# A change to a kernel

A Trainium2 kernel in raw Bass. Each change is traced through the code before it is run; then its result is given, and at the end why.

## The inputs

From the reference program:

~~~python
kernel_name = 'mk_prb_d1_jaxref_r8_5c19c8'
_drawn_inputs = setup_inputs
def setup_inputs(seed: int=0):
    np.random.seed(seed)
    _w = jnp.asarray
    def _L0_attn_setup():
        import jax, jax.numpy as jnp
        import numpy as np
        D_MODEL = 256
        N_HEADS = 16
        HEAD_DIM = D_MODEL // N_HEADS
        B, T = (2, 256)
        key = jax.random.key(seed)
        ks = jax.random.split(key, 9)
        s = 0.02
        x = jax.random.normal(ks[0], (B, T, D_MODEL), dtype=jnp.float32)
        Wq = jax.random.normal(ks[1], (N_HEADS, D_MODEL, HEAD_DIM), dtype=jnp.float32) * s
        bq = jax.random.normal(ks[2], (N_HEADS, HEAD_DIM), dtype=jnp.float32) * s
        Wk = jax.random.normal(ks[3], (N_HEADS, D_MODEL, HEAD_DIM), dtype=jnp.float32) * s
        bk = jax.random.normal(ks[4], (N_HEADS, HEAD_DIM), dtype=jnp.float32) * s
        Wv = jax.random.normal(ks[5], (N_HEADS, D_MODEL, HEAD_DIM), dtype=jnp.float32) * s
        bv = jax.random.normal(ks[6], (N_HEADS, HEAD_DIM), dtype=jnp.float32) * s
        Wo = jax.random.normal(ks[7], (D_MODEL, D_MODEL), dtype=jnp.float32) * s
        bo = jax.random.normal(ks[8], (D_MODEL,), dtype=jnp.float32) * s
        return {'x': x, 'Wq': Wq, 'bq': bq, 'Wk': Wk, 'bk': bk, 'Wv': Wv, 'bv': bv, 'Wo': Wo, 'bo': bo}
    _L0_attn_in = _L0_attn_setup()
    def _L0_ffn_setup():
        import jax, jax.numpy as jnp
        import numpy as np
        NUM_EXPERTS = 8
        TOP_K = 2
        HIDDEN = 256
        INTER = 256
        SWIGLU_LIMIT = 7.0
        BATCH, SEQ = (4, 256)
        key = jax.random.key(seed)
        k0, k1, k2, k3, k4 = jax.random.split(key, 5)
        x = jax.random.normal(k0, (BATCH, SEQ, HIDDEN), jnp.float32)
        Wr = jax.random.normal(k1, (HIDDEN, NUM_EXPERTS), jnp.float32) * 0.02
        Wg = jax.random.normal(k2, (NUM_EXPERTS, HIDDEN, INTER), jnp.float32) * 0.02
        Wu = jax.random.normal(k3, (NUM_EXPERTS, HIDDEN, INTER), jnp.float32) * 0.02
        Wd = jax.random.normal(k4, (NUM_EXPERTS, INTER, HIDDEN), jnp.float32) * 0.02
        return {'hidden_states': x, 'Wr': Wr, 'Wg': Wg, 'Wu': Wu, 'Wd': Wd}
    _L0_ffn_in = _L0_ffn_setup()
    _d = {'L0_attn_x': _L0_attn_in['x'], 'L0_attn_Wq': _L0_attn_in['Wq'], 'L0_attn_bq': _L0_attn_in['bq'], 'L0_attn_Wk': _L0_attn_in['Wk'], 'L0_attn_bk': _L0_attn_in['bk'], 'L0_attn_Wv': _L0_attn_in['Wv'], 'L0_attn_bv': _L0_attn_in['bv'], 'L0_attn_Wo': _L0_attn_in['Wo'], 'L0_attn_bo': _L0_attn_in['bo'], 'L0_ffn_Wr': _L0_ffn_in['Wr'], 'L0_ffn_Wg': _L0_ffn_in['Wg'], 'L0_ffn_Wu': _L0_ffn_in['Wu'], 'L0_ffn_Wd': _L0_ffn_in['Wd']}
    _x0 = _d['L0_attn_x']
    _d['L0_attn_x'] = jax.random.normal(jax.random.fold_in(jax.random.key(seed), 1), (2, 1024, 256), dtype=_x0.dtype)
    del _x0
    return _d
def setup_inputs(seed=0):
    import zlib
    import numpy as np
    out = dict(_drawn_inputs(seed))
    spreads = {}
    factors = {'L0_attn_Wq': 8.0,
     'L0_attn_bq': 8.0,
     'L0_attn_Wk': 8.0,
     'L0_attn_bk': 64.0,
     'L0_attn_Wv': 6.421,
     'L0_attn_bv': 8.0,
     'L0_attn_Wo': 5.035,
     'L0_attn_bo': 9.348,
     'L0_ffn_Wr': 5.46,
     'L0_ffn_Wg': 4.738,
     'L0_ffn_Wu': 4.684,
     'L0_ffn_Wd': 4.687}
    for name, (base, spread) in spreads.items():
        noise = np.random.default_rng([zlib.crc32(name.encode()), seed]).standard_normal(out[name].shape)
        drawn = base * np.exp(spread * noise) if base else spread * noise
        out[name] = jnp.asarray(drawn.astype(out[name].dtype))
    for name, factor in factors.items():
        out[name] = (out[name] * factor).astype(out[name].dtype)
    return out
~~~

## The kernel

This version passes the check below. Parts that the changes do not touch are left out, as marked.

~~~python
from contextlib import ExitStack
import concourse.bass as bass
import numpy as np
from concourse import mybir
F32 = mybir.dt.float32
BF16 = mybir.dt.bfloat16
I32 = mybir.dt.int32
U32 = mybir.dt.uint32
ALU = mybir.AluOpType
ACT = mybir.ActivationFunctionType
AX = mybir.AxisListType
P = 128
B, T, D = 2, 1024, 256
H, HD = 16, 16
E, F = 8, 256
N = B * T
NT = N // P
TB = T // P
DC = D // P
# ... lines 20 to 24 left out
UH = 4
G = H // UH
UNITS = B * G
PARTS = 3
RUNS = ((0, 0, 0, 3), (3 * HD, 1, 0, 2), (5 * HD, 2, 0, 1))
PACKS = 2 * len(RUNS)
MAXROW = 6 * HD
KROWS = MAXROW + PARTS
SLOTS = 2
RING = 4
VISIT = 2
VW = HD + 1
VROW = H * VW + 32 - VW
STEPS = [(c, j) for c in range(T // BANK) for j in range((c + 1) * BANK // P)]
NS = len(STEPS)
HALF = TB // 2
CHUNKS = [(h, i, s) for c in range(2) for h in range(UH) for i in range(HALF * c, HALF * (c + 1))
          for s in range(i * P // BANK + 1)]
NCH = len(CHUNKS)
EARLY = sum(i < HALF for _, i, _ in CHUNKS)
# ... lines 45 to 48 left out
LATE = NT - 4
MAX_TILES = 2 * N // P + E - 1
# ... lines 51 to 61 left out
DIAG = [sum(diagonal(m) for m in range(n)) for n in range(NS + 1)]
def masked_before(g):
    return DIAG[NS] * (g // NS) + DIAG[g % NS]
def pv_counted(g):
    return sum(not last_of_half(m % NS) for m in range(VISIT - 1, g + 1, VISIT))
def visit_of(g):
    return g // VISIT * VISIT + VISIT - 1
def chunk_width(m):
    _, i, s = CHUNKS[m]
    return min(P * (i + 1) - BANK * s, BANK)
def on_diagonal(m):
    _, i, s = CHUNKS[m]
    return s == i * P // BANK
def qk_tile(k):
    return k // 8, k // 4 % 2, k % 2, k // 2 % 2
def stored(k, part):
    return part if qk_tile(k)[2] else PARTS - 1 - part
def packs_landed(u, half):
    return PACKS * (2 * (u // SLOTS) + half + 1)
def neg_of(u, c):
    return min(c, 1) if u == 0 else u + 1
def negs_landed(x):
    u = NEGS[x][0]
    return PARTS * sum(v % SLOTS == u % SLOTS for v, _, _ in NEGS[:x + 1])
HAND = 50
LAG = {"PE": 205, "ACT": 170, "DVE": 140, "POOL": 150, "SP": 50}
ROOM = {"nat": 3, "s": 3, "y": 2, "qk": 2, "v": 2}
class Planner:
# ... lines 90 to 100 stand in the diff
        for key, job in self.jobs.items():
            for before in job[1]:
                follow[before].append(key)
        ready = {}
        open_ = {}
        for key, left in waiting.items():
            if not left:
                open_.setdefault(key[0], {})[key] = 0
        engines = sorted({key[0] for key in self.jobs})
        free_at = dict.fromkeys(engines, 0)
        banks = [0] * BANKS
        holder = {}
        held = {}
# ... lines 114 to 119 stand in the diff
            for engine in engines:
# ... lines 121 to 127 stand in the diff
                        if not room or held.get(kind, 0) >= ROOM.get(kind, BANKS):
                            continue
                        if kind != "y" and len(room) == 1 and not held.get("y"):
                            continue
                        at = max(at, min(room))
                    at = max(at, now)
                    due += STAY * (engine == "PE" and own != mode)
                    if pick is None or (at, due) < pick[:2]:
                        pick = (at, due, key)
                if pick and (best is None or pick < best):
                    best = pick
# ... lines 139 to 145 stand in the diff
                held[takes[0]] = held.get(takes[0], 0) + 1
                bank_of[takes] = bank
            if engine == "PE":
                at += SWITCH.get((mode, own), 20)
# ... lines 150 to 155 stand in the diff
            if frees:
                banks[holder.pop(frees)] = end + lag
                held[frees[0]] -= 1
            for later in follow[key]:
                same = later[0] == engine and later[1][0] == stage[0]
                ready[later] = max(ready.get(later, 0), end if same else end + lag)
# ... lines 162 to 173 stand in the diff
    def pe(stage, ns, after=(), due=0, takes=None, mode="f", lag=None):
        job("PE", stage, ns, after, due, takes, None, mode, lag)
    a0, a1 = PACE["attention"]
    m0, m1 = PACE["experts"]
    weight = [step_span(n)[1] + 100 for n in range(NS)]
    due_at = [a0 + (a1 - a0) * (u * sum(weight) + sum(weight[:n])) / (UNITS * sum(weight))
              for u in range(UNITS) for n in range(NS)] + [a1]
    nat_weight = [chunk_width(m) + 150 for m in range(NCH)]
    def nat_due(u, m):
        if u == 0:
            return 5000 if m < EARLY else 30000 + 400 * (m - EARLY)
        begin, end = due_at[NS * (u - 1)], due_at[NS * u]
# ... lines 186 to 198 stand in the diff
    for k in range(QKS):
# ... lines 200 to 206 stand in the diff
        job("DVE", ("resid", k), 662, [("ACT", ("hi", k))] + ([("POOL", ("lo", k - 2))] if k >= 2 else []), due=due,
            frees=("qk", k))
# ... lines 209 to 215 stand in the diff
           due=due, takes=("v", t))
        job("ACT", ("v", t), 325, [("PE", ("v", t))], due=due, frees=("v", t))
        if t == 0:
            job("DVE", ("v_ones",), 530, due=25)
    def dve(stage, ns, after, due, frees=None):
        job("DVE", stage, ns, after, due, frees=frees)
    dve(("top",), 1200, [("ACT", ("v", NT - 1))], 20000)
    dve(("topi",), 2300, [("DVE", ("top",))], 20001)
    job("ACT", ("gates",), 216, [("DVE", ("topi",))], 20001)
    dve(("hot",), 1000, [("DVE", ("topi",))], 20002)
    pe(("route",), 1400, [("DVE", ("hot",))], 100, takes=("route",), mode="b")
    dve(("place",), 2900, [("PE", ("route",))], 20003, frees=("route",))
    for k in range(2):
        dve(("rows", k), 2150, [("DVE", ("place",))], 20004)
        dve(("tiles", k), 1900, [("DVE", ("place",))], 20004)
    pe(("list",), 2600, [("DVE", ("rows", 1)), ("DVE", ("tiles", 1))], 100, takes=("list",), mode="b")
# ... lines 232 to 256 stand in the diff
            after = [("SP", ("load", u, int(u > 0 or m >= EARLY)))]
            pe(("nat", u, m), width / 2.4 + 2, after, due, ("nat", u, m), "b")
            dve(("max", u, m), width * 1.04 + 72, [("PE", ("nat", u, m))], due, ("nat", u, m))
    for x, (u, c0, c1) in enumerate(NEGS):
        due = nat_due(u, 0)
        m = NCH - 1 if c1 == 2 else EARLY - 1
# ... lines 263 to 269 stand in the diff
        due, width = due_at[g], step_span(n)[1]
        for h in range(UH):
            pe(("s", g, h), width / 2.4 + 2, [("SP", ("neg", neg_of(u, c))), ("SP", ("ones",))], due, ("s", g, h), "b")
            after = [("PE", ("s", g, h))]
# ... lines 274 to 280 stand in the diff
        if g % VISIT < VISIT - 1:
            continue
        after = [("POOL", ("mask", m)) if diagonal(m % NS) else ("ACT", ("exp", m, UH - 1)) for m in range(g - VISIT + 1, g + 1)]
        after += [("ACT", ("v", TB * (u // G + 1) - 1))] if n < VISIT and u % G == 0 else []
        work = sum(step_span(m % NS)[1] for m in range(g - VISIT + 1, g + 1)) * 4 / 2.4
        pe(("pv", g), work, after, due_at[g + 1] - 100, ("y", u, c) if j < VISIT else None, "c")
        if last_of_half(n):
            due = due_at[g + 1]
            before = (u, 0) if c else (u - 1, 1)
            after = [("PE", ("pv", g))] + ([("PE", ("y_t", *before))] if g >= HALF else [])
            job("ACT", ("y", u, c), 465, after, due - 1000, frees=("y", u, c))
            pe(("y_t", u, c), 450, [("ACT", ("y", u, c))], due, ("y_t", u, c))
            after = [("PE", ("y_t", u, c))]
            if u == 0:
                after += [("DVE", ("list",))]
            if u == G:
                after += [("PE", ("proj_t", HALF * c + HALF - 1))]
            dve(("norm", u, c), 626, after, due, ("y_t", u, c))
            if u % G == G - 1:
                for t in range(TB * (u // G) + HALF * c, TB * (u // G) + HALF * (c + 1)):
                    pdue = due + 4000 * (t % HALF) if t < LATE else due
                    pe(("proj_t", t), 220, [("DVE", ("norm", u, c))], pdue, ("proj_t", t))
                    after = [("PE", ("proj_t", t)), ("PE", ("proj", t - 2)) if t >= 2 else ("PE", ("bias",))]
                    job("ACT", ("yt", t), 252, after, pdue, frees=("proj_t", t))
                    pe(("proj", t), 853, [("ACT", ("yt", t))], pdue, ("proj", t))
                    after = [("PE", ("proj", t)), ("POOL", ("residual", t))]
# ... lines 307 to 327 stand in the diff
    for t in range(NT):
# ... lines 329 to 338 stand in the diff
FIRST_OF = {"qk1": "qk", "gu1": "gu"}
def fill_of(stage):
    kind = stage[0]
    if kind == "pv":
        g = stage[1]
        u, n = divmod(g, NS)
        return ("y", u, STEPS[n][0]) if STEPS[n][1] < VISIT else None
    fill = (FIRST_OF.get(kind, kind), *stage[1:])
    return fill if fill in BANK_OF else None
FILL_AT = {}
for _stage in ORDER["PE"]:
    _fill = fill_of(_stage)
    if _fill:
        FILL_AT[_fill] = (BANK_OF[_fill], sum(bank == BANK_OF[_fill] for bank, _ in FILL_AT.values()))
def build(nc, x_d, wqk_d, wvr_d, bqk_d, bv_d, wo_d, bo_d, wgu_d, wd_d, out_d):
    with ExitStack() as ctx:
        def sb(name, shape, dt=F32):
            return ctx.enter_context(nc.sbuf_tensor(name, shape, dt))
        def sem(name):
            return ctx.enter_context(nc.semaphore(name))
        xn_d = nc.dram_tensor("xn_rows", [N, D], F32).ap()
        qk_d = nc.dram_tensor("qk_parts", [2, 2, PARTS, HD, H // 2, N], BF16).ap()
        z_d = nc.dram_tensor("expert_rows", [2 * N, D], F32).ap()
        x = sb("x", [P, NT, D])
        xnt_moe = sb("xnt", [P, DC, N])
        wqk = sb("wqk", [P, 2, DC, H * HD])
        wvr = sb("wvr", [P, DC, H * HD + E])
        wo = sb("wo", [P, DC, D])
        bqk = sb("bqk", [P, 2, 2])
        bv = sb("bv", [P, DC])
        bo = sb("bo", [P, D])
# ... lines 370 to 374 left out
        stage = sb("stage", [P, 2, PARTS, T], BF16)
# ... lines 376 to 380 left out
        xn = probs[:, 0:2, :, :].rearrange("p a h n -> p (a h n)").rearrange("p (t d) -> p t d", d=D)
# ... lines 382 to 395 left out
        ones = sb("ones", [P, P], BF16)
# ... lines 397 to 430 left out
        wgu = sb("wgu", [P, E * DC * 2 * F])
        wd = xnt_moe[:, :, :].rearrange("p c n -> p (c n)")
        xg = sb("xg", [P, 2, D])
        xgt = sb("xgt", [P, 2, DC, P])
        tanh = sb("tanh", [P, 2, F])
        tile_bufs = sb("tile_bufs", [P, 3, 2, D])
        hid = tile_bufs[:, 0, :, :]
        hidt = tile_bufs[:, 1, :, :].rearrange("p r (c t) -> p r c t", c=DC)
        yo = tile_bufs[:, 2, :, :]
        z = stage[:, :, :, :].rearrange("p a b t -> p (a b t)").bitcast(F32).rearrange("p (r k d) -> p r k d", k=2, d=D)
# ... lines 441 to 447 left out
        wqk_in = sem("wqk_in")
        wvr_in = sem("wvr_in")
        wo_in = sem("wo_in")
        wgu_in = sem("wgu_in")
        wd_in = sem("wd_in")
        consts = sem("consts")
        const_step = sem("const_step")
        v_ones = sem("v_ones")
# ... lines 456 to 458 left out
        xn_ready = sem("xn_ready")
        xn_out = sem("xn_out")
        qk_hi = sem("qk_hi")
        qk_mid = sem("qk_mid")
        qk_lo = sem("qk_lo")
        qk_out = [sem(f"qk_out{i}") for i in range(2)]
        bias_wide = sem("bias_wide")
        residual_ready = sem("residual_ready")
        pack_in = [sem(f"pack_in{i}") for i in range(SLOTS)]
        ones_in = sem("ones_in")
        neg_step = sem("neg_step")
        neg_cols = sem("neg_cols")
        neg_in = [sem(f"neg_in{i}") for i in range(SLOTS)]
        probs_masked = sem("probs_masked")
        pv_done = sem("pv_done")
        y_raw = sem("y_raw")
# ... lines 475 to 494 left out
        def wait_room(pe, stage):
            bank, n = FILL_AT[stage]
# ... lines 497 to 499 left out
        def wait_filled(eng, stage):
            bank, n = FILL_AT[stage]
            eng.wait_ge(filled[bank], n + 1)
            return bank
        def wait_freed(eng, stage):
            bank, n = FILL_AT[stage]
# ... lines 506 to 513 left out
        def walk(engine, stages):
            for kind, *args in ORDER[engine]:
                stages[kind](*args)
        def span_rows(q):
            return slice(4 * q, 4 * q + 4)
        block = ctx.enter_context(nc.Block())
        @block.sync
        def _(sp):
            def load_x(q):
                sp.dma_start(x[:, span_rows(q), :],
                             x_d[P * 4 * q:P * 4 * (q + 1), :].rearrange("(t p) d -> p t d", p=P)).then_inc(x_in[q], 16)
            def spread_ones():
                sp.wait_ge(consts, 2)
# ... lines 527 to 536 stand in the diff
                for part in range(PARTS):
                    cols = slice(T * b + BANK * n, T * b + BANK * (n + 1))
                    sp.dma_start(qk_d[:, grp, part, :, :, cols].rearrange("o d h t -> (d h) o t"),
                                 stage[:, w % 2, part, :].rearrange("p (o t) -> p o t", o=2)).then_inc(qk_out[w % 2], 16)
            def load_half(u, c):
                b, g = divmod(u, G)
                grp, h0 = divmod(UH * g, H // 2)
                sp.wait_ge(qk_out[c], 16 * PARTS * (2 * b + grp + 1))
                for row, *first, length in RUNS:
                    for op, pack in enumerate((packq, packk)):
                        src = qk_d[op, grp, first[op]:first[op] + length, :, h0:h0 + UH, T * b + BANK * c:T * b + BANK * (c + 1)]
                        sp.dma_start(pack[row:row + HD * length, u % SLOTS, c, :, :],
                                     src.rearrange("r d h t -> (r d) h t")).then_inc(pack_in[u % SLOTS], 16)
            def load(u, half):
                if u >= SLOTS:
                    wait_filled(sp, ("s", NS * (u - SLOTS + 1) - 1, UH - 1))
                if u:
                    load_half(u, 0)
                load_half(u, half)
            def neg_rows(k):
                u, c0, c1 = NEGS[k]
                wait_freed(sp, ("neg", k))
                for part in range(PARTS):
                    dst = packq[MAXROW + part:MAXROW + part + 1, u % SLOTS, c0:c1, :, :]
# ... lines 561 to 574 stand in the diff
                        sp.wait_ge(scatter_out[s], 16 * len(range(s, MAX_TILES, 2)))
                    for s in qk_out:
                        sp.wait_ge(s, 16 * PARTS * QKS // 4)
                if t >= ZS:
                    sp.wait_ge(summed, t - ZS + 1)
                sp.dma_start(z[:, t % ZS, :, :],
                             z_d[2 * P * t:2 * P * (t + 1), :].rearrange("(p k) d -> p k d", k=2)).then_inc(z_in[t % ZS], 16)
            def store_out(t):
                if t < LATE:
                    sp.wait_ge(summed, t + 1)
# ... lines 585 to 592 stand in the diff
            steps = [0]
            def chain(ins):
                ins.then_inc(const_step, 1)
                steps[0] += 1
                pool.wait_ge(const_step, steps[0])
            def identities():
                pool.memset(neghalf[:, :], -0.5)
                chain(pool.memset(ident[:, :], 0.0))
                chain(pool.affine_select(out=ident[:, :], in_=ident[:, :], compare_op=ALU.not_equal, fill=1.0, base=0,
                                         pattern=[[-1, P]], channel_multiplier=1))
                chain(pool.tensor_copy(identb[:, :], ident[:, :]))
            def mask_and_ones():
                chain(pool.memset(maskrow[:, :], 0.0))
# ... lines 606 to 608 left out
                chain(pool.memset(ones_row, 1.0))
            def counters():
                chain(pool.memset(lower[:, :], 0.0))
# ... lines 612 to 614 left out
                pool.memset(ones[:, :], 1.0)
                for to, pattern, base, step in ((iota8, [[1, E]], 0, 0), (iota128, [[P, NT]], 0, 0),
# ... lines 617 to 620 left out
                chain(ins)
# ... lines 622 to 624 left out
            def inverse_deviation(q):
                pool.wait_ge(var_ready, q + 1)
                pool.tensor_tensor(rstd[:, span_rows(q)], vareps[:, span_rows(q)], neghalf[:, :], ALU.pow)\
                    .then_inc(rstd_ready, 1)
            def qk_lo_part(k):
# ... lines 630 to 632 left out
                pool.tensor_tensor(stage[:, w % 2, stored(k, 2), cols], resid[:, k % 2, :], stage[:, w % 2, stored(k, 1), cols],
                                   ALU.subtract).then_inc(qk_lo, 1)
            def add_bias_to_x(t):
                wait_freed(pool, ("bias",))
                pool.wait_ge(xn_ready, NT)
                pool.tensor_tensor(x[:, t, :], x[:, t, :], bo[:, :], ALU.add).then_inc(residual_ready, 1)
            def gather(i):
                if i == 0:
                    pool.wait_ge(token_ready, 1)
                    pool.wait_ge(xn_out, 16 * 4)
                if i >= 2:
                    wait_filled(pool, ("x", i - 2))
                pool.indirect_dma_start(out=xg[:, i % 2, :], out_offset=None, in_=xn_d,
# ... lines 646 to 653 left out
                wait_freed(pool, ("s", g, UH - 1))
                cols = probs[:, g % RING, :, 0:P]
                pool.affine_select(out=cols, in_=cols, compare_op=ALU.is_ge, fill=0.0, base=0,
                                   pattern=[[0, UH], [1, P]], channel_multiplier=-1).then_inc(probs_masked, 1)
            walk("POOL", {"const": constants, "rstd": inverse_deviation, "lo": qk_lo_part, "residual": add_bias_to_x,
# ... lines 659 to 664 stand in the diff
            def qk_hi_part(k):
                _, grp, op, n = qk_tile(k)
                w = k // 2
                if k == 0:
                    act.wait_ge(wqk_in, 32)
                bank = wait_filled(act, ("qk", k))
                if w >= 2:
                    act.wait_ge(qk_out[w % 2], 16 * PARTS * (w // 2))
                act.activation(stage[:, w % 2, stored(k, 0), BANK * op:BANK * (op + 1)], psum[:, bank, :], ACT.Identity,
                               bias=bqk[:, op, grp:grp + 1], scale=1.0).then_inc(qk_hi, 1)
            def qk_mid_part(k):
                wait_freed(act, ("qk", k))
                cols = slice(BANK * (k % 2), BANK * (k % 2 + 1))
                act.copy(stage[:, k // 2 % 2, stored(k, 1), cols], resid[:, k % 2, :]).then_inc(qk_mid, 1)
            def copy_v(t):
                if t == 0:
                    act.wait_ge(v_ones, 1)
# ... lines 682 to 684 left out
                act.copy(lg[:, t, :], psum[:, bank, H * HD:H * HD + E]).then_inc(freed[bank], 1)
            def gates():
                act.wait_ge(gate_logit, 1)
                act.activation(eg[:, :], dl[:, :], ACT.Exp).then_inc(gate_exp, 1)
            def exps(g, h):
                _, width = step_span(g % NS)
                bank = wait_filled(act, ("s", g, h))
                if g == 0 and h == 0:
                    act.wait_ge(xn_out, 16 * 4)
                    wait_filled(act, ("xnt", 3, DC - 1))
# ... lines 695 to 705 left out
            def copy_yt(t):
                bank = wait_filled(act, ("proj_t", t))
                wait_filled(act, ("proj", t - 2) if t >= 2 else ("bias",))
                act.copy(yt[:, t % 2, :, :], psum[:, bank, 0:D].rearrange("p (a t) -> p a t", a=DC)).then_inc(freed[bank], 1)
            def copy_xgt(i):
                bank = wait_filled(act, ("x", i))
                if i >= 2:
                    wait_filled(act, ("gu", i - 2))
                act.copy(xgt[:, i % 2, :, :], psum[:, bank, 0:D].rearrange("p (c t) -> p c t", c=DC)).then_inc(freed[bank], 1)
            def silu_gate(i):
                bank = wait_filled(act, ("gu", i))
                if i >= 2:
                    wait_freed(act, ("gu", i - 2))
                act.activation(tanh[:, i % 2, :], psum[:, bank, 0:F], ACT.Tanh, scale=0.5).then_inc(tanh_ready, 1)
            def copy_hidt(i):
                bank = wait_filled(act, ("h", i))
                if i >= 2:
                    wait_filled(act, ("d", i - 2))
                act.copy(hidt[:, i % 2, :, :], psum[:, bank, 0:F].rearrange("p (c t) -> p c t", c=DC)).then_inc(freed[bank], 1)
            def copy_yo(i):
                bank = wait_filled(act, ("d", i))
# ... lines 727 to 739 stand in the diff
            count = {}
            def chain(s, ins):
                ins.then_inc(s, 1)
                count[s.name] = count.get(s.name, 0) + 1
                dve.wait_ge(s, count[s.name])
            def variance(q):
# ... lines 746 to 748 left out
                chain(ln_step, ins)
                for t in range(4 * q, 4 * q + 4):
                    ins = dve.bn_aggr(mv[:, t, :], stats[:, t, :])
                chain(ln_step, ins)
                dve.tensor_scalar(vareps[:, span_rows(q)], mv[:, span_rows(q), 1], EPS, None, ALU.add).then_inc(var_ready, 1)
            def normalise_rows(q):
                dve.wait_ge(rstd_ready, q + 1)
                for t in range(4 * q, 4 * q + 4):
                    dve.tensor_scalar(xn[:, t, :], x[:, t, :], mv[:, t, 0:1], rstd[:, t:t + 1], ALU.subtract, ALU.mult)\
                       .then_inc(xn_ready, 1)
            def qk_resid_part(k):
                _, grp, op, n = qk_tile(k)
                bank, _ = FILL_AT[("qk", k)]
# ... lines 762 to 764 left out
                dve.scalar_tensor_tensor(resid[:, k % 2, :], psum[:, bank, :], bqk[:, op, grp:grp + 1],
                                         stage[:, k // 2 % 2, stored(k, 0), BANK * op:BANK * (op + 1)], ALU.add, ALU.subtract)\
                   .then_inc(freed[bank], 1)
            def ones_beside_v():
                dve.memset(v[:, :, 0:H * VW].rearrange("p t (h w) -> p t h w", w=VW)[:, :, :, HD:VW], 1.0)
                dve.memset(v[:, :, H * VW:VROW], 1.0).then_inc(v_ones, 1)
            def widen_v_bias():
                dve.wait_ge(wvr_in, 32)
                dve.tensor_copy(yt[:, 0, :, :], bv[:, :].unsqueeze(2).to_broadcast([P, DC, P])).then_inc(bias_wide, 1)
            def add_bias():
                bank = wait_filled(dve, ("bias",))
                dve.wait_ge(wo_in, 32)
                dve.tensor_tensor(bo[:, :], psum[:, bank, 0:D], bo[:, :], ALU.add).then_inc(freed[bank], 1)
# ... lines 778 to 791 left out
            def negate_max(k):
# ... lines 793 to 797 left out
                if k:
                    wait_filled(dve, ("neg", k - 1))
# ... lines 800 to 805 left out
            def copy_neg(k):
                bank = wait_filled(dve, ("neg", k))
                if k:
                    u = NEGS[k - 1][0]
                    dve.wait_ge(neg_in[u % SLOTS], 16 * negs_landed(k - 1))
# ... lines 811 to 821 left out
            def add_experts(t):
                dve.wait_ge(z_in[t % ZS], 16 * (t // ZS + 1))
                if t < LATE:
                    wait_freed(dve, ("proj", t))
# ... lines 826 to 831 left out
            def add_projection(t):
                bank = wait_filled(dve, ("proj", t))
# ... lines 834 to 837 left out
                dve.tensor_tensor(x[:, t, :], psum[:, bank, 0:D], x[:, t, :], ALU.add).then_inc(freed[bank], 1)
# ... lines 839 to 849 left out
            def one_hot():
                chain(route_step, dve.tensor_copy(topf[:, :, :], topi[:, :, 0:2]))
                dve.wait_ge(consts, 3)
                for k in range(2):
                    ins = dve.tensor_tensor(hot[:, k, :, :], iota8[:, :].unsqueeze(1).to_broadcast([P, NT, E]),
# ... lines 855 to 857 left out
            def place_slots():
# ... lines 859 to 868 left out
                for k in range(2):
                    ins = dve.tensor_tensor(prod[:, k, :, :], hot[:, k, :, :], place[:, :, :], ALU.mult)
# ... lines 871 to 888 left out
            def tile_experts():
# ... lines 890 to 893 left out
                dve.tensor_scalar(eid[:, :], eidf[:, :], float(E - 1), None, ALU.min).then_inc(eid_ready, 1)
            def list_slots():
                bank = wait_filled(dve, ("list",))
# ... lines 897 to 902 left out
                wait_freed(dve, ("list",))
# ... lines 904 to 910 left out
            def hidden(i):
                bank, _ = FILL_AT[("gu", i)]
# ... lines 913 to 921 left out
                         "experts": tile_experts, "list": list_slots, "gates": gate_values, "widen": widen_v_bias,
# ... lines 923 to 925 left out
        def _(pe):
            expert = {}
            def transpose_xn(q, c):
                if q == 0 and c == 0:
                    pe.wait_ge(consts, 1)
                bank, full = wait_room(pe, ("xnt", q, c))
                pe.wait_ge(xn_ready, 4 * q + 4)
# ... lines 933 to 935 left out
            def qk_product(k, c):
                b, grp, op, n = qk_tile(k)
                bank, _ = FILL_AT[("qk", k)]
# ... lines 939 to 941 left out
            def project_qk_first(k):
                b, grp, op, n = qk_tile(k)
                if k == 0:
                    pe.wait_ge(wqk_in, 32)
                if grp == op == 0:
                    for c in range(DC):
                        wait_freed(pe, ("xnt", 2 * b + n, c))
                wait_room(pe, ("qk", k))
                qk_product(k, 0)
            def project_qk(k):
                qk_product(k, 1).then_inc(filled[FILL_AT[("qk", k)][0]], 1)
            def project_v(t):
                if t == 0:
                    pe.wait_ge(wvr_in, 32)
                if t % 4 == 0:
                    for c in range(DC):
                        wait_freed(pe, ("xnt", t // 4, c))
                bank, full = wait_room(pe, ("v", t))
                for c in range(DC):
                    ins = pe.matmul(psum[:, bank, 0:H * HD + E], xnt_moe[:, c, P * t:P * (t + 1)], wvr[:, c, :],
                                    start=c == 0, stop=c == DC - 1)
                ins.then_inc(full, 1)
            def route():
# ... lines 965 to 967 left out
                for t in range(NT - 1):
                    left = NT - 1 - t
                    pe.matmul(psum[:, bank, E * (t + 1):P].rearrange("p (t e) -> p t e", e=E), ones[:, :],
                              hots[:, t:t + 1, :].to_broadcast([P, left, E]), start=False, stop=t == NT - 2,
                              skip_group_check=True)
                for t in range(NT):
                    ins = pe.matmul(psum[:, bank, P:P + E], ones[:, :], hots[:, t, :], start=False, stop=t == NT - 1,
                                    skip_group_check=True)
                ins.then_inc(full, 1)
            def list_tokens():
                pe.wait_ge(rows_ready, 2)
                pe.wait_ge(digits_ready, 2)
                bank, full = wait_room(pe, ("list",))
# ... lines 981 to 985 left out
            def project_bias():
                pe.wait_ge(bias_wide, 1)
                pe.wait_ge(wo_in, 32)
                bank, full = wait_room(pe, ("bias",))
                for c in range(DC):
                    ins = pe.matmul(psum[:, bank, 0:D], yt[:, 0, c, :], wo[:, c, :], start=c == 0, stop=c == DC - 1)
                ins.then_inc(full, 1)
            def natural(u, m):
                h, i, s = CHUNKS[m]
                width = chunk_width(m)
                if m in (0, EARLY):
                    pe.wait_ge(pack_in[u % SLOTS], 16 * packs_landed(u, int(u > 0 or m > 0)))
                bank, full = wait_room(pe, ("nat", u, m))
                pe.matmul(psum[:, bank, 0:width], packq[0:MAXROW, u % SLOTS, i // HALF, h, P * (i % HALF):P * (i % HALF + 1)],
                          packk[0:MAXROW, u % SLOTS, s, h, 0:width], start=True, stop=True).then_inc(full, 1)
            def transpose_neg(k):
                pe.wait_ge(neg_cols, k + 1)
                bank, full = wait_room(pe, ("neg", k))
                pe.transpose(psum[0:96, bank, 0:P // 2].bitcast(BF16), negm[:, :, :, :, :].rearrange("p a c h i -> p (a c h i)"),
                             identb[:, :]).then_inc(full, 1)
            def scores(g, h):
# ... lines 1007 to 1011 left out
                if j == 0 and h == 0:
                    pe.wait_ge(neg_in[u % SLOTS], 16 * negs_landed(neg_of(u, c)))
                bank, full = wait_room(pe, ("s", g, h))
                pe.matmul(psum[:, bank, 0:width], packk[0:KROWS, u % SLOTS, j // HALF, h, P * (j % HALF):P * (j % HALF + 1)],
                          packq[0:KROWS, u % SLOTS, c, h, t0 - BANK * c:t0 - BANK * c + width], start=True, stop=True)\
                  .then_inc(full, 1)
            def weigh_v(g):
# ... lines 1019 to 1027 left out
                for m in range(g - VISIT + 1, g + 1):
                    j = STEPS[m % NS][1]
                    t0, width = step_span(m % NS)
                    for h in range(UH):
                        at = VW * (UH * gr + h)
# ... lines 1033 to 1049 left out
            def project(t):
                if t == 0:
                    pe.wait_ge(wo_in, 32)
                wait_freed(pe, ("proj_t", t))
                bank, full = wait_room(pe, ("proj", t))
# ... lines 1055 to 1063 left out
            def gu_product(i, c):
                bank, _ = FILL_AT[("gu", i)]
# ... lines 1066 to 1068 left out
            def gate_up_first(i):
                if i == 0:
                    pe.wait_ge(eid_ready, 1)
                    pe.wait_ge(wgu_in, 16 * 8)
                expert[i] = pe.value_load(eid[0:1, i:i + 1], min_val=0, max_val=E - 1)
                wait_freed(pe, ("x", i))
                wait_room(pe, ("gu", i))
                gu_product(i, 0)
            def gate_up(i):
                gu_product(i, 1).then_inc(filled[FILL_AT[("gu", i)][0]], 1)
            def transpose_hidden(i):
                wait_freed(pe, ("gu", i))
# ... lines 1081 to 1084 left out
            def down(i):
                if i == 0:
                    pe.wait_ge(wd_in, 16 * 8)
# ... lines 1088 to 1101 left out
def kernel(**inputs):
# ... lines 1103 to 1111 left out
    def experts(w):
# ... lines 1113 to 1115 left out
        "wqk": np.stack([chunked(groups(a["L0_attn_Wq"])), chunked(groups(a["L0_attn_Wk"]))], axis=1),
        "wvr": chunked(np.concatenate([heads(a["L0_attn_Wv"]), a["L0_ffn_Wr"]], axis=1)),
        "bqk": np.stack([groups(a["L0_attn_bq"]).reshape(2, P).T, groups(a["L0_attn_bk"]).reshape(2, P).T], axis=1),
# ... lines 1119 to 1132 left out
~~~

## The check

Each version is built for the chip and then run in the instruction-level simulator with its race detector on. The run must end, and the outputs must be finite and agree with the reference within bounds. A version can fail by a data race, a semaphore race, a deadlock, NaN or inf, wrong values, a read of memory that it has not written, or a refusal by the build. The simulator fills memory that was never written with NaN and refuses most reads of bytes that still belong to an earlier tile.

## Change 1, to the kernel above

~~~diff
--- before.py
+++ after.py
@@ -90,11 +90,11 @@
     def __init__(self):
         self.jobs = {}
         self.last = {}
-    def job(self, engine, stage, ns, after=(), due=0, takes=None, frees=None, mode="", lag=None):
+    def job(self, engine, stage, ns, after=(), due=0, takes=None, frees=None, mode="", lag=None, size=0):
         lag = LAG[engine] if lag is None else lag
         chain = self.last.get((engine, stage[0]))
         self.last[engine, stage[0]] = (engine, stage)
-        self.jobs[engine, stage] = (ns, [*after, *([chain] if chain else [])], due, takes, frees, mode, lag)
+        self.jobs[engine, stage] = (ns, [*after, *([chain] if chain else [])], due, takes, frees, mode, lag, size)
     def run(self):
         waiting = {key: set(job[1]) for key, job in self.jobs.items()}
         follow = {key: [] for key in self.jobs}
@@ -114,6 +114,7 @@
         mode = ""
         order = {engine: [] for engine in engines}
         bank_of = {}
+        queue = {}
         self.start = {}
         for _ in range(len(self.jobs)):
             best = None
@@ -121,7 +122,7 @@
                 pick = None
                 now = free_at[engine]
                 for key, at in open_.get(engine, {}).items():
-                    ns, _, due, takes, frees, own, _ = self.jobs[key]
+                    ns, _, due, takes, frees, own, _, _ = self.jobs[key]
                     if takes:
                         room = [t for b, t in enumerate(banks) if b not in holder.values()]
                         kind = takes[0]
@@ -139,7 +140,7 @@
             assert best, ("stuck", [k for e in open_.values() for k in e][:20])
             at, _, key = best
             engine, stage = key
-            ns, _, _, takes, frees, own, lag = self.jobs[key]
+            ns, _, _, takes, frees, own, lag, size = self.jobs[key]
             if takes:
                 bank = min((b for b in range(BANKS) if b not in holder.values()), key=lambda b: banks[b])
                 holder[takes] = bank
@@ -150,6 +151,9 @@
                 mode = own
             end = at + ns
             free_at[engine] = end
+            if size:
+                queue[engine] = max(queue.get(engine, 0), at + 300) + size / RATE
+                lag = max(queue[engine] - end, 0) + lag
             self.start[key] = at
             order[engine].append(stage)
             del open_[engine][key]
@@ -162,12 +166,13 @@
                 waiting[later].discard(key)
                 if not waiting[later]:
                     open_.setdefault(later[0], {})[later] = ready[later]
-        self.end = max(self.start[key] + self.jobs[key][0] + self.jobs[key][6] for key in self.jobs)
+        self.end = max(self.start[key] + self.jobs[key][0] for key in self.jobs)
         return order, bank_of
 SWITCH = {("b", "b"): 5, ("f", "f"): 15, ("b", "f"): 95, ("f", "b"): 20, ("b", "c"): 105, ("f", "c"): 105,
           ("c", "b"): 110, ("c", "f"): 120}
 STAY = 4000
-PACE = dict(attention=(40000, 415000), experts=(85000, 395000))
+RATE = 220
+PACE = dict(attention=(40000, 415000), experts=(85000, 375000))
 def make_plan():
     p = Planner()
     job = p.job
@@ -186,13 +191,14 @@
         return begin + (end - begin) * 0.9 * sum(nat_weight[:m]) / sum(nat_weight)
     for n, (ns, due) in enumerate(((1100, -30), (2000, 30), (1800, 31))):
         job("POOL", ("const", n), ns, due=due)
-    job("SP", ("ones",), 500, [("POOL", ("const", 1))], due=2000, lag=3000)
+    job("SP", ("ones",), 500, [("POOL", ("const", 1))], due=2000, lag=2000, size=73728)
+    job("ACT", ("weights",), 3200, due=-50, lag=2000, size=1.2e6)
     for q in range(4):
-        job("SP", ("x", q), 450, lag=5000 + 1500 * q, due=-10)
+        job("SP", ("x", q), 500, lag=2000, due=-10, size=524288)
         job("DVE", ("stats", q), 1900, [("SP", ("x", q))], due=10 * q)
         job("POOL", ("rstd", q), 960, [("DVE", ("stats", q))], due=-20)
         job("DVE", ("ln", q), 1280, [("POOL", ("rstd", q))], due=10 * q - 5)
-        job("SP", ("ln", q), 450, [("DVE", ("ln", q))], due=2000 + q, lag=5000)
+        job("ACT", ("ln", q), 420, [("DVE", ("ln", q))], due=2000 + q, lag=2000, size=524288)
         for c in range(DC):
             pe(("xnt", q, c), 436, [("DVE", ("ln", q))], due=10 * q, takes=("xnt", q, c))
             job("ACT", ("xnt", q, c), 478, [("PE", ("xnt", q, c))], due=10 * q, frees=("xnt", q, c))
@@ -200,7 +206,7 @@
         b, grp, op, n = qk_tile(k)
         w = k // 2
         due = 10 * n + 6 + op if k < 4 else 15000 + 1500 * (k - 4)
-        after = [("ACT", ("xnt", 2 * b + n, c)) for c in range(DC)]
+        after = [("ACT", ("xnt", 2 * b + n, c)) for c in range(DC)] + [("ACT", ("weights",))]
         pe(("qk1", k), 853, after, due=due, takes=("qk", k))
         pe(("qk2", k), 853, [("PE", ("qk1", k))], due=due - 1)
         job("ACT", ("hi", k), 570, [("PE", ("qk2", k))] + ([("SP", ("store", w - 2))] if w >= 2 else []), due=due)
@@ -209,7 +215,7 @@
         job("ACT", ("mid", k), 524, [("DVE", ("resid", k))], due=due)
         job("POOL", ("lo", k), 1175, [("ACT", ("mid", k))], due=due)
         if op:
-            job("SP", ("store", w), 1350, [("POOL", ("lo", k))], due=due, lag=2500)
+            job("SP", ("store", w), 1500, [("POOL", ("lo", k))], due=due, lag=2000, size=786432)
     for t in range(NT):
         due = 10000 + 600 * t
         pe(("v", t), 884, [("ACT", ("xnt", t // 4, c)) for c in range(DC)] + ([("DVE", ("v_ones",))] if t == 0 else []),
@@ -232,25 +238,25 @@
     dve(("experts",), 1300, [("DVE", ("tiles", 1))], 20005)
     dve(("list",), 1300, [("PE", ("list",))], 20006, frees=("list",))
     dve(("gates",), 750, [("ACT", ("gates",))], 30000)
-    dve(("widen",), 228, [("DVE", ("v_ones",))], 12000)
+    dve(("widen",), 228, [("DVE", ("v_ones",)), ("DVE", ("ln", 3)), ("ACT", ("weights",))], 12000)
     pe(("bias",), 853, [("DVE", ("widen",))], 30000, takes=("bias",))
     dve(("bias",), 425, [("PE", ("bias",))], 30000, frees=("bias",))
     for t in range(NT):
         job("POOL", ("residual", t), 700, [("DVE", ("bias",)), ("DVE", ("ln", 3))], 45000 + 1000 * t)
     for e in range(8):
-        job("SP", ("wgu", e), 450, [("SP", ("ln", 3))], 40000 + 3000 * e, lag=4000)
+        job("ACT", ("wgu", e), 450, [("ACT", ("ln", 3))], 25000 + 2500 * e, lag=2000, size=524288)
     for e in range(8):
         q = e % 4
         after = [("PE", ("qk2", 8 * (q // 2) + 4 + 2 * (q % 2) + 1)), ("PE", ("v", 4 * q + 3))]
-        job("SP", ("wd", e), 450, after, 60000, lag=4000)
+        job("ACT", ("wd", e), 450, after, 60000, lag=2000, size=262144)
     for half in range(2):
-        job("SP", ("load", 0, half), 2700, [("SP", ("store", half))], 8 + 10 * half, lag=4500)
+        job("SP", ("load", 0, half), 2700, [("SP", ("store", half))], 8 + 10 * half, lag=2500, size=393216)
     for u in range(1, UNITS):
         b, g = divmod(u, G)
         after = [("SP", ("store", 4 * b + 2 * (g // 2) + n)) for n in range(2)]
         if u >= SLOTS:
             after += [("PE", ("s", NS * (u - SLOTS + 1) - 1, UH - 1))]
-        job("SP", ("load", u, 1), 5400, after, 20000 if u == 1 else nat_due(u, 0) - 30000, lag=5000)
+        job("SP", ("load", u, 1), 5400, after, 20000 if u == 1 else nat_due(u, 0) - 30000, lag=2500, size=786432)
     for u in range(UNITS):
         for m in range(NCH):
             width, due = chunk_width(m), nat_due(u, m)
@@ -263,7 +269,7 @@
         dve(("negate", x), 1200, [("DVE", ("max", u, m))], due)
         pe(("neg", x), 60, [("DVE", ("negate", x))], due, ("neg", x), "b")
         dve(("neg", x), 220, [("PE", ("neg", x))], due, ("neg", x))
-        job("SP", ("neg", x), 1350, [("DVE", ("neg", x))], due, lag=1500)
+        job("SP", ("neg", x), 1700, [("DVE", ("neg", x))], due, lag=2000, size=8192)
     for g in range(NS * UNITS):
         u, n = divmod(g, NS)
         c, j = STEPS[n]
@@ -274,7 +280,7 @@
             if g >= RING:
                 after += [("PE", ("pv", visit_of(g - RING)))]
             if g == 0:
-                after += [("SP", ("ln", 3)), ("PE", ("xnt", 3, 1))]
+                after += [("ACT", ("ln", 3)), ("PE", ("xnt", 3, 1))]
             job("ACT", ("exp", g, h), width * 0.833 + 50, after, due, frees=("s", g, h))
         if diagonal(n):
             job("POOL", ("mask", g), 700, [("ACT", ("exp", g, UH - 1))], due)
@@ -307,21 +313,21 @@
                     dve(("proj", t), 335, after + ([("DVE", ("sum", t))] if t >= LATE else []), pdue, ("proj", t))
     for i in range(MAX_TILES):
         due = m0 + (m1 - m0) * i / MAX_TILES
-        after = [("DVE", ("list",)), ("SP", ("ln", 3))] if i == 0 else []
+        after = [("DVE", ("list",)), ("ACT", ("ln", 3))] if i == 0 else []
         if i >= 2:
             after += [("PE", ("x", i - 2))]
         job("POOL", ("gather", i), 1000, after, due - 8000, lag=2000)
         pe(("x", i), 220, [("POOL", ("gather", i))], due, ("x", i))
         job("ACT", ("xgt", i), 252, [("PE", ("x", i))] + ([("PE", ("gu2", i - 2))] if i >= 2 else []), due,
             frees=("x", i))
-        pe(("gu1", i), 853, [("ACT", ("xgt", i)), ("DVE", ("experts",)), ("SP", ("wgu", 7))], due + 500, ("gu", i))
+        pe(("gu1", i), 853, [("ACT", ("xgt", i)), ("DVE", ("experts",)), ("ACT", ("wgu", 7))], due + 500, ("gu", i))
         pe(("gu2", i), 853, [("PE", ("gu1", i))], due + 500)
         job("ACT", ("tanh", i), 280, [("PE", ("gu2", i))] + ([("DVE", ("hid", i - 2))] if i >= 2 else []), due + 1000)
         dve(("hid", i), 780, [("ACT", ("tanh", i))] + ([("PE", ("h", i - 2))] if i >= 2 else []), due + 1000, ("gu", i))
         pe(("h", i), 220, [("DVE", ("hid", i))], due + 1500, ("h", i))
         job("ACT", ("hidt", i), 252, [("PE", ("h", i))] + ([("PE", ("d", i - 2))] if i >= 2 else []), due + 1500,
             frees=("h", i))
-        pe(("d", i), 853, [("ACT", ("hidt", i)), ("SP", ("wd", 7))], due + 2000, ("d", i))
+        pe(("d", i), 853, [("ACT", ("hidt", i)), ("ACT", ("wd", 7))], due + 2000, ("d", i))
         job("ACT", ("yo", i), 280, [("PE", ("d", i))] + ([("POOL", ("scatter", i - 2))] if i >= 2 else []), due + 2000,
             frees=("d", i))
         job("POOL", ("scatter", i), 1000, [("ACT", ("yo", i))], due + 2000, lag=1800)
@@ -329,10 +335,10 @@
         after = [("POOL", ("scatter", MAX_TILES - 1)), ("SP", ("store", QKS // 2 - 1)), ("DVE", ("gates",))]
         if t >= ZS:
             after += [("DVE", ("sum", t - ZS))]
-        job("SP", ("z_load", t), 450, after, m1 + 1000 * t, lag=3000)
+        job("SP", ("z_load", t), 450, after, m1 + 1000 * t, lag=2000, size=262144)
         after = [("SP", ("z_load", t)), ("DVE", ("proj", t)) if t < LATE else ("POOL", ("residual", t))]
         dve(("sum", t), 912, after, m1 + 1000 * t)
-        job("SP", ("out", t), 450, [("DVE", ("sum" if t < LATE else "proj", t))], m1 + 1000 * t + 500, lag=2500)
+        job("SP", ("out", t), 450, [("DVE", ("sum" if t < LATE else "proj", t))], m1 + 1000 * t + 500, lag=2000, size=131072)
     order, bank_of = p.run()
     return order, bank_of, p
 ORDER, BANK_OF, PLANNED = make_plan()
@@ -527,10 +533,6 @@
                 sp.dma_start(packk[MAXROW:KROWS, :, :, :, :].rearrange("p s c h t -> p (s c h t)")
                              .rearrange("p (r t) -> p r t", t=T),
                              ones_row[MAXROW:KROWS, :].unsqueeze(1).to_broadcast([PARTS, SLOTS * UH, T])).then_inc(ones_in, 16)
-            def store_xn(q):
-                sp.wait_ge(xn_ready, 4 * (q + 1))
-                sp.dma_start(xn_d[P * 4 * q:P * 4 * (q + 1), :].rearrange("(t p) d -> p t d", p=P),
-                             xn[:, span_rows(q), :]).then_inc(xn_out, 16)
             def store(w):
                 b, grp, _, n = qk_tile(2 * w)
                 sp.wait_ge(qk_lo, 2 * w + 2)
@@ -561,14 +563,6 @@
                     begin = UH * TB * part
                     sp.dma_start(dst.rearrange("o c h (i t) -> o (c h i) t", t=P),
                                  negt[begin + UH * HALF * c0:begin + UH * HALF * c1, :]).then_inc(neg_in[u % SLOTS], 16)
-            def load_wgu(e):
-                w = E * DC * 2 * F // 8
-                sp.dma_start(wgu[:, w * e:w * (e + 1)], wgu_d[:, w * e:w * (e + 1)]).then_inc(wgu_in, 16)
-            def load_wd(e):
-                w, q = E * DC * D // 8, e % 4
-                wait_filled(sp, ("qk", 8 * (q // 2) + 4 + 2 * (q % 2) + 1))
-                wait_filled(sp, ("v", 4 * q + 3))
-                sp.dma_start(wd[:, w * e:w * (e + 1)], wd_d[:, w * e:w * (e + 1)]).then_inc(wd_in, 16)
             def load_z(t):
                 if t == 0:
                     for s in range(2):
@@ -585,8 +579,7 @@
                 else:
                     wait_freed(sp, ("proj", t))
                 sp.dma_start(out_d[P * t:P * (t + 1), :], x[:, t, :]).then_inc(out_done, 16)
-            walk("SP", {"x": load_x, "ones": spread_ones, "ln": store_xn, "store": store, "load": load, "neg": neg_rows,
-                        "wgu": load_wgu, "wd": load_wd, "z_load": load_z, "out": store_out})
+            walk("SP", {"x": load_x, "ones": spread_ones, "store": store, "load": load, "neg": neg_rows, "z_load": load_z, "out": store_out})
             sp.wait_ge(out_done, 16 * NT)
         @block.gpsimd
         def _(pool):
@@ -659,6 +652,25 @@
                           "gather": gather, "scatter": scatter, "mask": mask})
         @block.scalar
         def _(act):
+            def load_weights():
+                act.dma_start(wqk[:, :, :, :], wqk_d).then_inc(wqk_in, 16)
+                act.dma_start(bqk[:, :, :], bqk_d).then_inc(wqk_in, 16)
+                act.dma_start(wvr[:, :, :], wvr_d).then_inc(wvr_in, 16)
+                act.dma_start(bv[:, :], bv_d).then_inc(wvr_in, 16)
+                act.dma_start(wo[:, :, :], wo_d).then_inc(wo_in, 16)
+                act.dma_start(bo[:, :], bo_d.partition_broadcast(P)).then_inc(wo_in, 16)
+            def store_xn(q):
+                act.wait_ge(xn_ready, 4 * (q + 1))
+                act.dma_start(xn_d[P * 4 * q:P * 4 * (q + 1), :].rearrange("(t p) d -> p t d", p=P),
+                             xn[:, span_rows(q), :]).then_inc(xn_out, 16)
+            def load_wgu(e):
+                w = E * DC * 2 * F // 8
+                act.dma_start(wgu[:, w * e:w * (e + 1)], wgu_d[:, w * e:w * (e + 1)]).then_inc(wgu_in, 16)
+            def load_wd(e):
+                w, q = E * DC * D // 8, e % 4
+                wait_filled(act, ("qk", 8 * (q // 2) + 4 + 2 * (q % 2) + 1))
+                wait_filled(act, ("v", 4 * q + 3))
+                act.dma_start(wd[:, w * e:w * (e + 1)], wd_d[:, w * e:w * (e + 1)]).then_inc(wd_in, 16)
             def copy_xnt(q, c):
                 bank = wait_filled(act, ("xnt", q, c))
                 act.copy(xnt_moe[:, c, 4 * P * q:4 * P * (q + 1)], psum[:, bank, :]).then_inc(freed[bank], 1)
@@ -727,13 +739,7 @@
                 if i >= 2:
                     act.wait_ge(scatter_out[i % 2], 16 * (i // 2))
                 act.mul(yo[:, i % 2, :], psum[:, bank, 0:D], 0.5).then_inc(freed[bank], 1)
-            act.dma_start(wqk[:, :, :, :], wqk_d).then_inc(wqk_in, 16)
-            act.dma_start(bqk[:, :, :], bqk_d).then_inc(wqk_in, 16)
-            act.dma_start(wvr[:, :, :], wvr_d).then_inc(wvr_in, 16)
-            act.dma_start(bv[:, :], bv_d).then_inc(wvr_in, 16)
-            act.dma_start(wo[:, :, :], wo_d).then_inc(wo_in, 16)
-            act.dma_start(bo[:, :], bo_d.partition_broadcast(P)).then_inc(wo_in, 16)
-            walk("ACT", {"xnt": copy_xnt, "v": copy_v, "hi": qk_hi_part, "mid": qk_mid_part, "gates": gates, "exp": exps,
+            walk("ACT", {"weights": load_weights, "ln": store_xn, "wgu": load_wgu, "wd": load_wd, "xnt": copy_xnt, "v": copy_v, "hi": qk_hi_part, "mid": qk_mid_part, "gates": gates, "exp": exps,
                          "y": copy_y, "yt": copy_yt, "xgt": copy_xgt, "tanh": silu_gate, "hidt": copy_hidt, "yo": copy_yo})
         @block.vector
         def _(dve):
~~~

### Trace

1. The hunks in diff order.
 - `Planner.job` gains `size`; the stored tuple grows from 7 to 8 fields.
 - `run` gains `queue`, two 8-name unpackings, and a lag lengthened by `size / RATE`; `self.end` drops the lag.
 - Constants: `RATE = 220`, and the experts pace ends at 375000 instead of 395000.
 - `make_plan`: job `("ACT", ("weights",))` is new; `ln`, `wgu` and `wd` move from SP to ACT; SP times and sizes change; `qk1` and `widen` gain dependencies; `exp 0`, `gather 0`, `gu1` and `d` name the ACT jobs.
 - SP block: `store_xn`, `load_wgu` and `load_wd` leave, with their walk entries.
 - ACT block: the same three arrive with `load_weights`, and the six bare weight DMAs become its body. Buffers: `wqk, bqk, wvr, bv, wo, bo, xn, xn_d, wgu, wd` (over `xnt_moe`). Semaphores: `wqk_in, wvr_in, wo_in, xn_out, wgu_in, wd_in`.

2. Does the planner still run? The tuple is `(ns, after, due, takes, frees, mode, lag, size)`, eight entries. `ns, _, due, takes, frees, own, _, _` and `ns, _, _, takes, frees, own, lag, size` each take eight. `jobs[key][0]` is still ns. `RATE` is a global read only when `make_plan()` runs, after its definition. Candidates compare as (at, due, key) with distinct keys of strings and integers. Closed.

3. Does every renamed dependency exist? `exp 0` and `gather 0` name `("ACT", ("ln", 3))`; `gu1` names `("ACT", ("wgu", 7))`; `d` names `("ACT", ("wd", 7))`. All are created. `wgu` follows `("ACT", ("ln", 3))`. The printed later uses of SP keys are `ones, store, load, neg, x, z_load`, all still SP jobs. The SP walk has handlers for `x, ones, store, load, neg, z_load, out`, exactly the SP job kinds. The ACT walk holds `weights, ln, wgu, wd` beside the old kinds. No missing handler.

4. Are the weights issued before anything on ACT needs them? At time 0 `weights` has no predecessor and due -50, whereas the other ACT jobs depend on PE, DVE or SP work finishing later. It is picked first on ACT, so the instruction order begins with the same six DMAs. `act.wait_ge(wqk_in, 32)` in `qk_hi_part(0)` follows them. PE waits `wvr_in` 32 and `wo_in` 32; DVE waits 32 in `widen_v_bias` and `add_bias`. Each semaphore gets two DMAs of 16, so each threshold is the full total. Closed.

5. `store_xn` on ACT. It waits `xn_ready >= 4 * (q + 1)`: 4, 8, 12, 16. `normalise_rows(q)` increments once per row tile, four per q, so q=0 reads tiles 0 to 3, and q=3 reads 12 to 15 at 16. The planner chains `ln` on ACT in q order, each after `("DVE", ("ln", q))`. The four transfers add 64 to `xn_out`; both printed waits ask for `16 * 4`, the full total, so no partial count can satisfy them. That matters because the Trainium skill's DMA page says that completion is not FIFO per issuing engine.

6. Can ACT block itself at `exps(0, 0)`? It waits `xn_out >= 64`, whose DMAs now sit in its own program. If any `ln` stood later, ACT would wait for ever. The plan's `after += [("ACT", ("ln", 3)), ("PE", ("xnt", 3, 1))]` places `ln 3`, and by the chain 0 to 2, earlier. A DMA completes without the sequencer advancing, so the wait ends.

7. Overwriting of `xn`. It aliases `probs[:, 0:2]`. Its readers are the four stores and the PE transposes. Before the first exp ACT waits for 64 and for `("xnt", 3, DC - 1)`. PE matmuls complete in program order by the skill's TensorE page, and the planner chains `xnt`, so every transpose is over. `exp 1` follows on the same ACT stream. Closed.

8. `gather(0)` reads `xn_d` after `xn_out` 64 and `token_ready` 1. Its plan names `("ACT", ("ln", 3))`. The DRAM writes have landed at the full count. Closed.

9. `load_wgu`: `w = 8 * 2 * 2 * 256 / 8 = 1024`; e=0 covers columns 0:1024, e=4 covers 4096:5120, e=7 covers 7168:8192, all 8192 columns. `wgu` is its own tensor, so no earlier reader needs waiting for. PE waits `wgu_in` at 128, eight times 16. A DMA from ACT is allowed: source and destination accesses are the unchanged ones, with no cast added.

10. `load_wd` over `xnt_moe`. `w = 512`, and the flattened `[2, 2048]` gives chunk c = e // 4, columns 512q to 512q+511.
 - e=0, q=0 waits for `qk` 5 and `v` 3.
 - e=5, q=1 waits for `qk` 7 and `v` 7.
 - e=7, q=3 waits for `qk` 15 and `v` 15.
 `qk_tile(5)` is b=0, grp=1, op=1, n=0, the last reader of quarter 0; `qk_tile(15)` is b=1, grp=1, op=1, n=1, the last for quarter 3. `project_qk` increments after chunk 1. Earlier `qk` and `v` tiles precede by chains and PE order. The ACT copies that wrote these columns were read by PE before the fills, so the write after write is ordered too. `down` waits for 128.

11. Can those waits close a cycle now that they block ACT? ACT drains banks that PE needs, so a misplaced `wd` could. The plan lists `("PE", ("qk2", ...))` and `("PE", ("v", 4 * q + 3))` before each `wd`. A job is taken only after its predecessors, and a bank only when its holder has been freed. The overall pick order therefore satisfies every listed wait and bank wait. For `ln`, the wait is `("DVE", ("ln", q))`, also listed. `wgu` waits for nothing. No cycle arises.

12. `widen` now follows `ln 3` and `weights`. It writes `yt[:, 0]`; PE reads that in `project_bias` after `bias_wide`, and `copy_yt(0)` waits for fill `("bias",)` before overwriting. The actual waits are unchanged. `wvr_in` comes from the first ACT job, so DVE cannot wait for ever.

13. Does some SP access lean on the removed DMAs standing beside it? `store` waits `qk_lo`; `load_half` waits `qk_out[c]` at 48 times a count; `neg_rows` waits `wait_freed(sp, ("neg", k))`; none reads `xn`, `wgu` or `wd`. `load_z(0)` waits for both `scatter_out` and both `qk_out` totals before writing over `stage`. Nothing there uses SP order against the moved transfers.

14. The new times reorder other stages. Is a shared count order-dependent? `FILL_AT` is recomputed from the new `ORDER["PE"]`, so thresholds follow it. `qk_out[w % 2]` is guarded by `act.wait_ge(qk_out[w % 2], 16 * PARTS * (w // 2))` before a stage slot is refilled. `copy_neg` waits for the previous negation to land. `pack_in[0]` takes loads (0,0) and (0,1), where a wait for 96 might see increments of the second load; by the skill a shared semaphore can pass early. That code and its `load` chain are untouched, and whether the new schedule exposes it is not settled by the printed lines. It remains an open doubt.

15. Could the planner get stuck on banks? Late `proj` tiles 12 to 15 can hold four banks until the experts finish. The experts' due times are now earlier, which lessens that pressure, and the reserve for `y` is unchanged. The full schedule cannot be computed by hand; several waits in left-out lines (`weigh_v`, `add_projection`) cannot be read either.

16. Weighing. No certain fault was met. The riskiest new access is the `wd` DMA from ACT over `xnt_moe`, closed by `wait_filled(act, ("v", 4 * q + 3))` with its `qk` partner and the matching plan entries; next is the `xn_out` wait of ACT on its own stores, closed by `("ACT", ("ln", 3))`. The remaining doubt is a reordering effect on `pack_in` or in unseen lines. A pass is expected.

Verdict before the run: it passes the check (chance of passing: 86 in 100).

### Result

The version failed with a semaphore race.

~~~text
SemaphoreRace: PE (I-4087) waits for semaphore $140 pack_in0 >= 96, which can be met by SP (I-67) (incremented it to 16), SP (I-68) (incremented it to 32), SP (I-69) (incremented it to 48), SP (I-70) (incremented it to 64), SP (I-71) (incremented it to 80), SP (I-72) (incremented it to 96) and also by SP (I-74) (incremented it to 112), SP (I-75) (incremented it to 128), SP (I-76) (incremented it to 144), SP (I-77) (incremented it to 160), SP (I-78) (incremented it to 176), SP (I-79) (incremented it to 192): on hardware the wait may pass after either.
~~~

## Trying a fix

Step 14 names it. PE's I-4087 is `natural(0, 0)` waiting for 96 on `pack_in0`; SP's I-67 to I-72 are `load(0, 0)`, and I-74 to I-79 are `load(0, 1)`, reaching 192. The new plan likely removed their ordering. SP must see 96 before issuing the second half.

~~~diff
--- before.py
+++ after.py
@@ -555,4 +555,6 @@
                 if u:
                     load_half(u, 0)
+                elif half:
+                    sp.wait_ge(pack_in[0], 16 * packs_landed(0, 0))
                 load_half(u, half)
             def neg_rows(k):
~~~

The second six increments now come after all six that PE's wait for 96 counts. SP's own wait is safe too, and it cannot deadlock: its six transfers are already issued and need no further SP instruction. No count or space changes, and `PE` order stays as planned. Units above 0 wait for both halves together. The remaining risk is a fault elsewhere in the reordered plan, in lines left out, that this first message hid. Chance of passing: 85 in 100.

The patched version passed the check.

The run confirms that the wait of SP for 96 removes the race; the patched version was not run on a chip. The patch cures the fault, and gives up the overlap of the two loads of unit 0 and of later SP work with the first. "SP must see 96 before issuing the second half" is too strong: a semaphore per half would also serve, and so would an SP wait on PE's fill of `("nat", 0, 0)`, if the plan also lists that fill before `load 0 1` so that the wait cannot close a cycle.

## Why change 1 failed

An increment outside the counted ones is safe if ordered after the wait or after those counted, by the checker's rule; the Trainium skill's DMA page warns about DMAs in flight that share a semaphore. On a chip PE could multiply rows of half 0 that have not arrived; no chip run shows it. Before the change, likely the planned SP and PE orders put PE's wait ahead of something SP awaited.

The trace in hindsight. Step 14 reached the place and dropped it: "That code and its `load` chain are untouched, and whether the new schedule exposes it is not settled". The bodies are untouched, but the diff changes the `("load", 0, half)` job from `lag=4500` to `lag=2500, size=393216`, alters the stores before it, and takes `ln`, `wgu` and `wd` off SP. The forecast of a pass leaned on the old order's protection surviving in the new one.

The printed code showed that no listed dependency carries it: the job `load 0 1` depends on `("SP", ("store", 1))` and its chain, never directly on `("nat", 0, 0)`. That made a race the leading risk; step 16 still called it a remaining doubt. Whether the new order really exposed it needed the planner to be worked through.

Step 15's claim that earlier expert due times lessen bank pressure was asserted, not calculated.

To carry over. When a change retimes or moves jobs in a planned schedule, list each DMA semaphore that two batches share with a wait at the first batch's total, and require a real wait, or a chain of real waits, that orders the second batch after that wait or after the first batch's landing; planned order that happened to separate them may not survive.
